# A change to a kernel

A Trainium2 kernel in raw Bass. Each change is traced through the code before it is run; then its result is given, and at the end why.

## The inputs

From the reference program:

~~~python
kernel_name = 'mk_macaron_d1_jaxref_r8_f5e803'
_drawn_inputs = setup_inputs
def setup_inputs(seed: int=0):
    np.random.seed(seed)
    _w = jnp.asarray
    def _L0_attn_setup():
        import jax, jax.numpy as jnp
        import numpy as np
        NUM_HEADS = 16
        EPS = float(jnp.finfo(jnp.float32).eps)
        def rms_norm(x, w):
            ms = jnp.mean(x * x, axis=-1, keepdims=True)
            return x * jax.lax.rsqrt(ms + EPS) * w
        key = jax.random.key(seed)
        k = jax.random.split(key, 5)
        B, N, D = (4, 256, 128)
        Dh = D // NUM_HEADS
        return {'x': jax.random.normal(k[0], (B, N, D), dtype=jnp.float32), 'Wq': jax.random.normal(k[1], (D, D), dtype=jnp.float32) * 0.02, 'Wk': jax.random.normal(k[2], (D, D), dtype=jnp.float32) * 0.02, 'Wv': jax.random.normal(k[3], (D, D), dtype=jnp.float32) * 0.02, 'Wo': jax.random.normal(k[4], (D, D), dtype=jnp.float32) * 0.02, 'qn_w': jnp.ones((Dh,), dtype=jnp.float32), 'kn_w': jnp.ones((Dh,), dtype=jnp.float32)}
    _L0_attn_in = _L0_attn_setup()
    def _L0_ffn_setup():
        import jax, jax.numpy as jnp
        import numpy as np
        K = 2
        key = jax.random.key(seed)
        ks = jax.random.split(key, 7)
        B, S, D, E = (2, 256, 128, 8)
        H = 4 * D
        sd = 1.0 / np.sqrt(D)
        sh = 1.0 / np.sqrt(H)
        return {'x': jax.random.normal(ks[0], (B, S, D), jnp.float32), 'Wr': jax.random.normal(ks[1], (D, E), jnp.float32) * sd, 'br': jax.random.normal(ks[2], (E,), jnp.float32) * sd, 'W1': jax.random.normal(ks[3], (E, D, H), jnp.float32) * sd, 'b1': jax.random.normal(ks[4], (E, H), jnp.float32) * sd, 'W2': jax.random.normal(ks[5], (E, H, D), jnp.float32) * sh, 'b2': jax.random.normal(ks[6], (E, D), jnp.float32) * sh}
    _L0_ffn_in = _L0_ffn_setup()
    _d = {'L0_attn_x': _L0_attn_in['x'], 'L0_attn_Wq': _L0_attn_in['Wq'], 'L0_attn_Wk': _L0_attn_in['Wk'], 'L0_attn_Wv': _L0_attn_in['Wv'], 'L0_attn_Wo': _L0_attn_in['Wo'], 'L0_attn_qn_w': _L0_attn_in['qn_w'], 'L0_attn_kn_w': _L0_attn_in['kn_w'], 'L0_ffn_Wr': _L0_ffn_in['Wr'], 'L0_ffn_br': _L0_ffn_in['br'], 'L0_ffn_W1': _L0_ffn_in['W1'], 'L0_ffn_b1': _L0_ffn_in['b1'], 'L0_ffn_W2': _L0_ffn_in['W2'], 'L0_ffn_b2': _L0_ffn_in['b2']}
    _x0 = _d['L0_attn_x']
    _d['L0_attn_x'] = jax.random.normal(jax.random.fold_in(jax.random.key(seed), 1), (4, 1024, 128), dtype=_x0.dtype)
    del _x0
    return _d
def setup_inputs(seed=0):
    import zlib
    import numpy as np
    out = dict(_drawn_inputs(seed))
    spreads = {'L0_attn_qn_w': (1.0, 0.6), 'L0_attn_kn_w': (1.0, 0.6)}
    factors = {'L0_attn_Wq': 5.068, 'L0_attn_Wk': 4.381, 'L0_attn_Wv': 3.987, 'L0_attn_Wo': 4.207}
    for name, (base, spread) in spreads.items():
        noise = np.random.default_rng([zlib.crc32(name.encode()), seed]).standard_normal(out[name].shape)
        drawn = base * np.exp(spread * noise) if base else spread * noise
        out[name] = jnp.asarray(drawn.astype(out[name].dtype))
    for name, factor in factors.items():
        out[name] = (out[name] * factor).astype(out[name].dtype)
    return out
~~~

## The kernel

This version passes the check below. Parts that the changes do not touch are left out, as marked.

~~~python
from contextlib import ExitStack
import concourse.bass as bass
from concourse import mybir
F32 = mybir.dt.float32
F16 = mybir.dt.float16
I32 = mybir.dt.int32
ALU = mybir.AluOpType
ACT = mybir.ActivationFunctionType
AX = mybir.AxisListType
P = 128
BATCH, N, D = 4, 1024, 128
E, HID = 8, 512
HC = HID // P
TILES = BATCH * N // P
SIZES = ((12, 8, 12), (16, 8, 8))
GROUPS = len(SIZES[0])
GT = max(max(sizes) for sizes in SIZES)
ST = 256
SUB = ST // P
FULL = 2 * TILES * P // ST
NST = FULL + E - 1
ENDS = tuple(tuple(2 * sum(sizes[:g + 1]) * P // ST - (E - 1) for g in range(GROUPS - 1)) + (NST,) for sizes in SIZES)
LEVELS = ((8, 16), (16, 24))
CAP = BATCH * N + ST
ROWS = E * CAP + (NST - FULL) * ST
DUMMY = E * CAP // ST - FULL
NPOS = max(b - a for ends in ENDS for a, b in zip((0,) + ends, ends))
PAD = 16
SEGS = GROUPS * E
# ... lines 30 to 32 left out
WUSED = B2_AT + 1
WSTEP = B2_AT + 4
EPS_LN = 1e-5
XSLOTS = 4
YSLOTS = 12
YOWN = 8
XD = D + 2
NOROW = 1 << 20
BIG = 3e38
class Group:
    def __init__(self, f, g):
        self.f, self.g, self.ph = f, g, GROUPS * f + g
        self.tiles = SIZES[f][g]
        self.start = sum(SIZES[f][:g])
        self.final = g == GROUPS - 1
        self.first = ENDS[f][g - 1] if g else 0
        self.end = ENDS[f][g]
        self.count = self.end - self.first
        assert self.tiles % 4 == 0 and self.tiles <= PAD
        self.quads = range((f * TILES + self.start) // 4, (f * TILES + self.start + self.tiles) // 4)
        self.cols = slice(self.start, self.start + self.tiles)
        self.scattered = 16 * 2 * sum(SIZES[i][g] for i in range(f + 1))
PHASES = [Group(f, g) for f in range(2) for g in range(GROUPS)]
FIRST = PHASES[:GROUPS]
SECOND = PHASES[GROUPS:]
def whole(f, t):
    near, far = LEVELS[f]
    if t < near:
        return ENDS[f][1] + E
    if t < far:
        return 2 * far * P // ST + E - 1 + max(0, FIRST[1].start + FIRST[1].tiles - far if f == 0 else 0)
    return NST
def outs(f, n, k):
    return len(range(k, f * NST + n, YSLOTS))
HEADS = 16
DH = D // HEADS
SCALE = DH ** -0.5
EPS_RMS = 1.1920928955078125e-07
BT = N // P
QUADS = HEADS // 4
SLOTS = 4
KROWS = SLOTS * DH
Q_POW, K_POW = 12, 10
UNSCALE = 2.0 ** -(Q_POW + K_POW)
BLOCKS = 8
VW = 16
PSLOTS = 8
RING = 3
YFREE = 5
NB = BATCH * BLOCKS
MAX_BOUND = 60.0
PARTS = ([range(BT * c, BT * (c + 1)) for c in range(BATCH)], [range(0, 16), range(16, 24), range(24, 28), range(28, 32)])
LOAD_AT = ((27, None, None, None), (28, 32, None, None))
class Plan:
    def __init__(self, blocks, bank, after=None):
        self.blocks = blocks
        keys = list(after.event) if after else []
        self.bank = dict(after.bank) if after else {}
        keys += [(kind, n) for block in blocks for kind, n, step in block if step is not None]
        self.event = {key: i for i, key in enumerate(keys)}
        for i, key in enumerate(keys):
            self.bank.setdefault(key, bank(i, *key))
        self.former = {}
        last = {}
        for i, key in enumerate(keys):
            self.former[key] = last.get(self.bank[key])
            last[self.bank[key]] = i
def turned(t):
    return [("turn_qk", t, 0)]
def project(b):
    items = []
    for t in range(b * BT, (b + 1) * BT, 2):
        items += [("turn_x", t, 0), ("qkv", t, 0), ("qkv", t + 1, 0), ("sums", t, None), ("sums", t + 1, None)]
    return items + [("rsqrt", b, None)]
GATES = {(0, 8): 2, (1, 12): 5}
SOON = 4
CLOSED = 24
EARLY = 5
def sent_by(n):
    return min(n - 1, (4 * n - 49) * 2 // 5)
def combines(tiles):
    return [("combine", t, None) for t in tiles]
def first_batch():
    blocks = [combines(range(4)), [("norm", 0, None)]]
    blocks.append(combines((4, 5)) + [("turn_x", 0, 0), ("qkv", 0, 1)])
    blocks.append(combines((6, 7)) + [("qkv", 1, 0), ("turn_x", 2, 1), ("sums", 0, None), ("sums", 1, None)])
    blocks.append([("norm", 1, None), ("qkv", 2, 0), ("qkv", 3, 1)])
    blocks.append([("turn_x", 4, 0), ("sums", 2, None), ("sums", 3, None), ("qkv", 4, 1)])
    blocks.append([("qkv", 5, 0), ("turn_x", 6, 1), ("sums", 4, None), ("sums", 5, None)])
    blocks.append([("qkv", 6, 0), ("qkv", 7, 1), ("sums", 6, None), ("sums", 7, None)])
    blocks.append([("rsqrt", 0, None), ("split", 0, None)])
    blocks.append([("split", 1, None), ("turn_qk", 0, 0), ("turn_qk", 1, 1)])
    blocks.append([("split", 2, None), ("turn_qk", 2, 1), ("split", 3, None)])
    blocks.append([("turn_qk", 3, 0), ("split", 4, None), ("turn_qk", 4, 1)])
    return [[] for _ in range(NST - len(blocks))] + blocks
def routing(ph):
    quads = PHASES[ph].quads
    items = [("r_turn", quads[0], 0)]
    for q in quads:
        items += [("r_turn", q + 1, 0)] * (q + 1 in quads) + [("router", q, 0)]
    return items + [("pick", ph, None), ("count", ph, 0), ("place", ph, None)]
def fast_plan():
    plan = [[]]
    r, A, B = SECOND[0].quads[0], SECOND[0].ph, SECOND[1].ph
    sums = {0: range(8, 12), 1: range(12, 16)}
    sums.update({K: range(12 + 2 * K, 14 + 2 * K) for K in range(2, 6)})
    sums.update({K: range(18 + K, 19 + K) for K in range(6, 14)})
    norms = {0: 2, 1: 3, 4: 4, 6: 5, 12: 6, 14: 7}
    rnorms = {16: 0, 17: 1, 18: 2, 24: 3, 26: 4, 28: 5, 31: 6}
    for K in range(NB + 4):
        b, k = divmod(K, BLOCKS)
        prep = K < NB and b + 1 < BATCH
        first = BT * (b + 1)
        evac = [("evac_o", K - 1, None)] if 1 <= K <= NB else []
        turn_o = [("turn_o", K - 1, 2)] if 1 <= K <= NB else []
        out = (lambda a, c: ([("turn_a", K - 4, a)], [("wo", K - 4, c)]) if K >= 4 else ([], []))
        chunk = [("norm", norms[K], None)] if K in norms else [("rnorm", rnorms[K], None)] if K in rnorms else []
        add = [combines((i,)) for i in sums.get(K, ())]
        if K == 0:
            items = []
            for t in range(EARLY, BT):
                items += [("split", t, None), ("turn_qk", t, t - EARLY + 1)]
            items += [x for xs in add for x in xs] + chunk
        elif K == 1:
            items = evac + turn_o + [("turn_x", 8, 3), ("qkv", 8, 4)] + add[0] + [("qkv", 9, 5)] + add[1] + add[2]
            items += [("sums", 8, None), ("sums", 9, None)] + add[3] + chunk
        elif K == 2:
            items = evac + turn_o + [("turn_x", 10, 3), ("qkv", 10, 4), ("qkv", 11, 5)] + add[0] + [("turn_x", 12, 6)]
            items += [("sums", 10, None), ("sums", 11, None), ("qkv", 12, 7), ("qkv", 13, 7)] + add[1]
            items += [("sums", 12, None), ("sums", 13, None)]
        elif K == 3:
            items = evac + turn_o + [("turn_x", 14, 3)] + add[0] + [("qkv", 14, 4), ("qkv", 15, 5)] + add[1]
            items += [("sums", 14, None), ("sums", 15, None), ("rsqrt", 1, None)]
        elif prep and k < 4:
            t = first + 2 * k
            turn_a, wo = out(6, 7) if chunk else out(5, 6)
            items = [("turn_x", t, 1)] + evac + turn_o + [("qkv", t, 3), ("qkv", t + 1, 4)] + chunk
            items += turn_a + wo + [x for xs in add for x in xs]
            items += [("sums", t, None), ("sums", t + 1, None)]
            if k == 3:
                items.append(("rsqrt", b + 1, None))
        elif prep:
            t = first + 2 * (k - 4)
            items = evac + [("split", t, None)] + turn_o + [("turn_qk", t, 3)]
            if chunk:
                turn_a, wo = out(4, 5)
                items += turn_a + wo + chunk + [("split", t + 1, None), ("turn_qk", t + 1, 7)] + sum(add, [])
            else:
                turn_a, wo = out(4, 6)
                items += [("split", t + 1, None)] + turn_a + [("turn_qk", t + 1, 5)] + wo + sum(add, [])
        elif K < NB:
            turn_a, wo = out(6, 7) if chunk else out(4, 5)
            items = evac + turn_o + chunk + turn_a + wo
        if K == 20:
            items.append(("r_turn", r, 7))
        if K == 21:
            items.append(("router", r, 7))
        if K == 22:
            items.append(("r_turn", r + 1, 7))
        if K == 23:
            items = items[:1] + [("router", r + 1, 1)] + items[1:]
        if K == 24:
            items = items[:1] + [("r_turn", r + 2, 1)] + items[1:2] + [("router", r + 2, 3)] + items[2:]
        if K == 25:
            items = items[:1] + [("r_turn", r + 3, 1)] + items[1:2] + [("router", r + 3, 3), ("pick", A, None)] + items[2:]
            items += [("count", A, 7), ("place", A, None)]
        if K == 27:
            items.append(("plan", A, None))
        if K == 28:
            items.append(("r_turn", r + 4, 7))
        if K == 29:
            items = items[:2] + [("assign", A, None), ("router", r + 4, 3)] + items[2:] + [("r_turn", r + 5, 6)]
        if K == 30:
            items = items[:1] + [("router", r + 5, 1)] + items[1:2] + [("pick", B, None)] + items[2:]
            items += [("count", B, 7), ("place", B, None)]
        if K >= NB:
            n = K - 4
            turn_o = [(kind, m, 0) for kind, m, _ in turn_o]
            items = evac + turn_o + [("turn_a", n, 0)] * (K == NB) + [("turn_a", n + 1, 0)] * (n + 1 < NB) + [("wo", n, 0)]
        steps = [step for _, _, step in items if step is not None]
        assert steps == sorted(steps), (K, items)
        plan.append(items)
    return plan
def general_plan():
    plan = []
    for b in range(BATCH):
        items = [("norm", 2 * b, None), ("norm", 2 * b + 1, None)] + project(b) if b else []
        for t in range(b * BT if b else EARLY, (b + 1) * BT):
            items += [("split", t, None)] + turned(t)
        if b == 0:
            items += combines(range(BT, TILES))
        items += [("general", b, None)]
        items += [x for t in range(b * BT, (b + 1) * BT) for x in (("turn_a", t, 0), ("wo", t, 0))]
        for G in SECOND[:2]:
            if b == (G.start + G.tiles) // BT:
                items += [("rnorm", n - TILES // 4, None) for n in G.quads] + routing(G.ph)
                if G is SECOND[0]:
                    items += [("plan", G.ph, None), ("assign", G.ph, None)]
        plan.append(items)
    plan[-1].append(("rnorm", SECOND[2].quads[0] - TILES // 4, None))
    return plan
def routes():
    blocks = [routing(0), routing(1)]
    q, r = FIRST[2].quads[0], SECOND[2].quads[0]
    beside = [[[("r_turn", q, 0), ("plan", 1, None)], [("router", q, 0), ("r_turn", q + 1, 0), ("assign", 1, None)],
               [("router", q + 1, 0), ("r_turn", q + 2, 0)], [("router", q + 2, 0), ("pick", 2, None)],
               [("count", 2, 0), ("place", 2, None)], [("plan", 2, None)], [("assign", 2, None)], [], [],
               [("gates", 0, None), ("gates", 1, None)], [("gates", 2, None)]],
              [[("r_turn", r, 0), ("rnorm", 7, None)], [("plan", 4, None), ("router", r, 0)],
               [("r_turn", r + 1, 0), ("assign", 4, None)], [("router", r + 1, 0)], [("pick", 5, None)],
               [("count", 5, 0), ("place", 5, None)], [("plan", 5, None)], [], [("assign", 5, None)], [],
               [("gates", 3, None), ("gates", 4, None)], [], [], [], [("gates", 5, None)]]]
    for f in range(2):
        beside[f] += [[] for _ in range(NST - len(beside[f]))]
    for t in range(CLOSED):
        beside[1][29 + t // 3 if t < 16 else 35 + (t - 16) // 2].append(("close", t, None))
    return blocks + beside[0] + beside[1], beside
PREFIX = Plan(first_batch(), lambda i, kind, n: 7)
FAST = Plan(fast_plan(), lambda i, kind, n: 6 + i % 2 if kind in ("turn_a", "wo") and n >= NB - 4 else 7, PREFIX)
GENERAL = Plan(general_plan(), lambda i, kind, n: 6 + i % 2, PREFIX)
_blocks, BESIDE = routes()
STARTING = sum(step is not None for block in _blocks[:2] for _, _, step in block)
ROUTES = Plan(_blocks, lambda i, kind, n: 7 if i >= STARTING else i % 2)
class Link:
    def __init__(self, eng, sem, at=0):
        self.eng, self.sem, self.at = eng, sem, at
    def __call__(self, ins):
        ins.then_inc(self.sem, 1)
        self.at = self.at + 1
        self.eng.wait_ge(self.sem, self.at)
def build(nc, x_in, wq, wk, wv, wo, qn, kn, wr, br, w1, b1, w2, b2, out):
    xs_dram = nc.dram_tensor("sorted_x", [ROWS, XD], F32).ap()
    y_dram = nc.dram_tensor("chosen_y", [2 * TILES * P, D], F32).ap()
    with ExitStack() as ctx:
        def sb(name, shape, dt=F32):
            return ctx.enter_context(nc.sbuf_tensor(name, shape, dt))
        def sem(name):
            return ctx.enter_context(nc.semaphore(name))
        psum = ctx.enter_context(nc.psum_tensor("psum", [P, 8, 512], F32))
        bank = [psum[:, i, :] for i in range(8)]
        ident = sb("ident", [P, P])
        ones = sb("ones", [P, P])
        before = sb("before", [P, P])
        erow_i = sb("erow_i", [P, E], I32)
        erow = sb("erow", [P, E])
        ecap_i = sb("ecap_i", [P, E], I32)
        ecap = sb("ecap", [P, E])
        etile_i = sb("etile_i", [P, SEGS], I32)
        etile = sb("etile", [P, SEGS])
        pos_i = sb("pos_i", [P, NPOS], I32)
        pos = sb("pos", [P, NPOS])
        estep = sb("estep", [P, SEGS])
        zeros = sb("zeros", [P, SUB, XD])
        token_i = sb("token_i", [P, TILES], I32)
        wr_sb = sb("wr_sb", [P, E])
        br_sb = sb("br_sb", [P, E])
        bias_rows = sb("bias_rows", [E * HC + E, P])
        weights = [sb(f"weights{f}", [P, E * WSTEP]) for f in range(2)]
        w_qkv = sb("w_qkv", [P, 3 * D])
        w_o = sb("w_o", [P, D])
        bias_cols = sb("bias_cols", [P, E * (HC + 1)])
        w_rows = sb("w_rows", [P, 4, D])
        w8 = sb("w8", [P, 3, DH])
        ident_h = sb("ident_h", [P, P], F16)
        wview = [w[:, :].rearrange("p (e s) -> p e s", e=E) for w in weights]
        X = sb("X", [P, TILES, D])
        XN = sb("XN", [P, TILES, XD])
        arena = sb("arena", [P, PSLOTS * 1024])
        at = [0]
        def carve(shape):
            n = 1
            for x in shape[1:]:
                n *= x
            view = arena[:, at[0]:at[0] + n]
            at[0] += n
            assert at[0] <= PSLOTS * 1024
            if len(shape) == 4:
                return view.rearrange("p (a b c) -> p a b c", a=shape[1], b=shape[2])
            return view.rearrange("p (a b) -> p a b", a=shape[1])
# ... lines 312 to 368 left out
        V = sb("V", [P, 2, BT, HEADS, VW])
# ... lines 370 to 397 left out
        dve_alink = sem("dve_alink")
# ... lines 399 to 413 left out
        aux_full = sem("aux_full")
        aux_read = sem("aux_read")
        squared = sem("squared")
        summed = sem("summed")
# ... lines 418 to 457 left out
        LOADS_W = 1 + E
        def full(pl):
            return r_full if pl is ROUTES else aux_full
        def read(pl):
            return r_read if pl is ROUTES else aux_read
        def turned_rows(n):
            if any(n in G.quads for G in SECOND[:2]):
                return own[:, 4 * (n % 2):4 * (n % 2) + 4, :].rearrange("p s d -> p (s d)")
            return xt[:, n % 2, :]
        block = ctx.enter_context(nc.Block())
        def branch(eng, attend):
            eng.wait_ge(bounded, 1)
            far = eng.value_load(unbounded[0:1, 0:1], min_val=0, max_val=1)
            with eng.If(far > 0):
                attend(GENERAL)
            with eng.Else():
                attend(FAST)
        @block.sync
        def _(sp):
            xv = x_in.rearrange("b (n p) d -> p (b n) d", p=P)
            def load_x(g):
                cols = FIRST[g].cols
                sp.dma_start(X[:, cols, :], xv[:, cols, :]).then_inc(x_loaded[g], 16)
            def load_weights(f, sem):
                sp.dma_start(wview[f][:, :, 0:HID], w1.rearrange("e d h -> d e h")).then_inc(sem, 16)
                for e in range(E):
                    sp.dma_start(wview[f][:, e, W2_AT:B1_AT].rearrange("p (c d) -> p c d", c=HC),
                                 w2[e].rearrange("(c p) d -> p c d", p=P)).then_inc(sem, 16)
# ... lines 486 to 492 left out
            sp.dma_start(bias_rows[E * HC:, :], b2).then_inc(b_loaded, 16)
            for i, w in enumerate((wq, wk, wv, wo)):
                sp.dma_start(w_rows[:, i, :], w).then_inc(a_loaded, 16)
            for i, w in enumerate((qn, kn)):
# ... lines 497 to 499 left out
            def part(dram, at):
                return dram[bass.ds(at, ST), :].rearrange("(j p) d -> p j d", p=P)
# ... lines 502 to 504 left out
            def experts(f):
                def load(n):
                    N = f * NST + n
# ... lines 508 to 518 left out
                def fetch(c):
                    tiles = PARTS[f][c]
                    for k in range(YSLOTS):
                        sp.wait_ge(y_out[k], 32 * outs(f, whole(f, tiles[-1]), k))
                    if f == 0 and c >= 2:
                        sp.wait_ge(combined, PARTS[f][c - 2][-1] + 1)
                    at = tiles[0] % (2 * BT) if f == 0 else tiles[0]
                    rows = y_dram[2 * P * tiles[0]:2 * P * (tiles[-1] + 1), :]
                    sp.dma_start(chosen[f][:, at:at + len(tiles), :, :],
                                 rows.rearrange("(t p k) d -> p t k d", p=P, k=2)).then_inc(y_in[f][c], 16)
                def blank_ends():
                    sp.wait_ge(planned, f * GROUPS + GROUPS)
                    for e in range(E):
                        at = sp.value_load(fill_at[0:1, e:e + 1], min_val=0, max_val=E * CAP - ST)
                        sp.dma_start(part(xs_dram, at), blank).then_inc(ends_in, 16)
# ... lines 534 to 546 left out
            def reload(pl):
                sp.wait_ge(combined, TILES)
                if pl is FAST:
                    sp.wait_ge(pv_done, 8 * BLOCKS * (BATCH - 1))
                else:
                    sp.wait_ge(attended, 1)
                load_weights(1, w_again)
# ... lines 554 to 562 left out
        def _(pool):
# ... lines 564 to 585 left out
            def scatter(G):
                pool.wait_ge(routed, G.ph + 1)
                for i in range(G.start, G.start + G.tiles):
                    for k in range(2):
                        pool.indirect_dma_start(xs_dram, bass.IndirectOffsetOnAxis(ap=dest[:, k, i:i + 1], axis=0),
                                                XN[:, i, :], None).then_inc(scattered[G.g], 16)
            def send(f, n):
                N = f * NST + n
                pool.wait_ge(ys_full, N + 1)
                for j in range(SUB):
                    pool.indirect_dma_start(y_dram, bass.IndirectOffsetOnAxis(ap=y_at[:, n, j:j + 1], axis=0),
                                            ys[N % YSLOTS][:, j, :], None, bounds_check=2 * TILES * P - 1,
                                            oob_is_err=False).then_inc(y_out[N % YSLOTS], 16)
            def square(pl, t):
                pool.wait_ge(aux_read, pl.event["qkv", t] + 1)
                if t >= 2:
                    pool.wait_ge(summed, t - 1)
                pool.tensor_tensor(sq[:, t % 2, :], qk[:, t % BT, :], qk[:, t % BT, :], ALU.mult).then_inc(squared, 1)
            def normalise(t, alink):
                heads = qh[:, t % 2, :].rearrange("p (h d) -> p h d", d=DH)
                keys = heads[:, HEADS:, :]
                pool.wait_ge(rs_ready, t // BT + 1)
                if t >= 2:
                    pool.wait_ge(stacked, t - 1)
                alink(pool.tensor_tensor(heads, qk[:, t % BT, :].rearrange("p (h d) -> p h d", d=DH),
                                         rs[:, t % BT, :].unsqueeze(2).to_broadcast([P, 2 * HEADS, DH]), ALU.mult))
                pool.tensor_tensor(keys, keys, w8[:, 2, :].unsqueeze(1).to_broadcast([P, HEADS, DH]), ALU.mult)\
                    .then_inc(normalised, 1)
            def beside(items, pl, alink):
                for kind, n, _ in items:
                    if kind == "sums":
                        square(pl, n)
                    elif kind == "split":
                        normalise(n, alink)
                    elif kind == "place":
                        scatter(PHASES[n])
            def attend(pl, alink):
                for items in pl.blocks:
                    beside(items, pl, alink)
# ... lines 625 to 644 left out
        def _(dve):
            link = Link(dve, dve_link)
            alink = Link(dve, dve_alink)
            def rsqrt(dst, src, tmp, link=link):
                link(dve.tensor_scalar(tmp.bitcast(I32), src.bitcast(I32), 1, None, ALU.logical_shift_right))
                link(dve.tensor_scalar(dst.bitcast(I32), tmp.bitcast(I32), -1.0, float(0x5f3759df), ALU.mult, ALU.add))
                for _ in range(3):
                    link(dve.tensor_tensor(tmp, dst, dst, ALU.mult))
                    link(dve.scalar_tensor_tensor(out=tmp, in0=tmp, scalar=-0.5, in1=src, op0=ALU.mult, op1=ALU.mult))
                    link(dve.scalar_tensor_tensor(out=dst, in0=tmp, scalar=1.5, in1=dst, op0=ALU.add, op1=ALU.mult))
# ... lines 655 to 667 left out
            def wide(ap):
                return ap.unsqueeze(2).to_broadcast([P, ap.shape[1], E])
            def norm_routed(f, tiles, link):
                if f:
                    for G in FIRST:
                        dve.wait_ge(scattered[G.g], 32 * G.tiles)
                layer_norm(tiles, xn_ready, link)
            def pick(ph, link):
                G = PHASES[ph]
                n = G.tiles
                for k, s in enumerate((sc, s2)):
                    e = eq[:, 0, 0:n, :]
                    link(dve.tensor_reduce(mx[k][:, 0:n], s[:, 0:n, :], AX.X, ALU.max))
                    link(dve.tensor_tensor(e, s[:, 0:n, :], wide(mx[k][:, 0:n]), ALU.is_equal))
                    link(dve.tensor_tensor(e, e, erow[:, :].unsqueeze(1).to_broadcast([P, n, E]), ALU.mult))
                    first = fst[:, 0:n] if k else XN[:, G.cols, D + 1]
                    link(dve.tensor_reduce(first, e, AX.X, ALU.max))
                    link(dve.tensor_tensor(oh[:, k, 0:n, :], e, wide(first), ALU.is_equal))
                    if k == 0:
                        link(dve.scalar_tensor_tensor(out=s2[:, 0:n, :], in0=oh[:, 0, 0:n, :], scalar=-BIG,
                                                      in1=sc[:, 0:n, :], op0=ALU.mult, op1=ALU.add))
                dve.tensor_tensor(both[:, 0:n, :], oh[:, 0, 0:n, :], oh[:, 1, 0:n, :], ALU.add).then_inc(picks, 1)
                dve.tensor_tensor(diff[:, G.g, 0:n], mx[1][:, 0:n], mx[0][:, 0:n], ALU.subtract)\
                    .then_inc(diff_ready, 1)
            def gates(G):
                n = G.tiles
                dve.wait_ge(gate_exp, G.ph + 1)
                link(dve.tensor_scalar(den[:, 0:n], e2[:, G.g, 0:n], 1.0, None, ALU.add))
                link(dve.reciprocal(den[:, 0:n], den[:, 0:n]))
                link(dve.tensor_scalar(gate[0][:, G.cols], den[:, 0:n], 0.5, None, ALU.mult))
                link(dve.tensor_tensor(gate[1][:, G.cols], gate[0][:, G.cols], e2[:, G.g, 0:n], ALU.mult))
            def sum_up(buf, src, n, link):
                s = 1
                while s < n:
                    link(dve.tensor_tensor(buf[:, 1 - src, PAD:PAD + n], buf[:, src, PAD:PAD + n],
                                           buf[:, src, PAD - s:PAD + n - s], ALU.add))
                    src, s = 1 - src, 2 * s
                return src
            def place_rows(ph, link):
                G = PHASES[ph]
# ... lines 708 to 718 left out
                ins = dve.tensor_tensor(known[:, 2 + G.g, :], rows[:, n, :], ecap[:, :], ALU.subtract)
                link(ins if G.final else dve.tensor_copy(run[:, 0, PAD, :], rows[:, n, :]))
            def plan_tiles(ph, link):
                G = PHASES[ph]
                J, W = G.g + 1, (G.g + 1) * E
                if G.g == 0:
                    dve.memset(bound[:, 0, :], 0.0)
                else:
                    dve.tensor_scalar(bound_i[:, 0:J - 1, :], known[:, 0:J - 1, :], float(ST - 1), None, ALU.add)
                link(dve.tensor_scalar(bound_i[:, J - 1, :], known[:, 2 + G.g, :], float(ST - 1 if G.final else 0),
                                       None, ALU.add))
                link(dve.tensor_scalar(bound_i[:, 0:J, :], bound_i[:, 0:J, :], ST.bit_length() - 1, None,
# ... lines 731 to 746 left out
                if G.final:
                    link(dve.tensor_tensor(fill_f[:, :], known[:, 2 + G.g, :], ecap[:, :], ALU.add))
                    link(dve.tensor_copy(fill_at[:, :], fill_f[:, :]))
                else:
                    link(dve.tensor_scalar(taken[:, 0:W], starts[:, 0:W], -1.0, float(G.count), ALU.mult, ALU.add))
                    link(dve.tensor_scalar(taken[:, 0:W], taken[:, 0:W], 0.0, None, ALU.max))
# ... lines 753 to 755 left out
            def assign(ph, link):
                G = PHASES[ph]
# ... lines 758 to 774 left out
            def combine(f, t):
                c = [t in tiles for tiles in PARTS[f]].index(True)
                at = t % (2 * BT) if f == 0 else t
                dve.wait_ge(y_in[f][c], 16)
                for k in range(2):
                    ins = dve.scalar_tensor_tensor(out=X[:, t, :], in0=chosen[f][:, at, k, :],
                                                   scalar=gate[k][:, t:t + 1], in1=X[:, t, :],
                                                   op0=ALU.mult, op1=ALU.add)
                    if k == 0:
                        ins.then_inc(half_in, 1)
                        dve.wait_ge(half_in, f * TILES + t + 1)
                    else:
                        ins.then_inc(combined, 1)
            def experts(f):
                def turned(n):
                    N = f * NST + n
                    dve.wait_ge(xs_turned, N + 1)
                    dve.scalar_tensor_tensor(out=y_at[:, n, :], in0=xs[:, N % XSLOTS, :, D + 1],
                                             scalar=code[:, n:n + 1], in1=xs[:, N % XSLOTS, :, D],
                                             op0=ALU.not_equal, op1=ALU.add)
                    dve.tensor_copy(xst[:, N % 2, :], bank[4][:, 0:ST]).then_inc(xst_full, 1)
                def rows(n):
                    N = f * NST + n
                    dve.wait_ge(o_full, N + 1)
                    if N >= YSLOTS:
                        dve.wait_ge(y_out[N % YSLOTS], 32 * (N // YSLOTS))
                    dve.tensor_copy(ys[N % YSLOTS], bank[5][:, 0:ST].rearrange("p (j d) -> p j d", d=D))\
                        .then_inc(ys_full, 1)
# ... lines 803 to 812 left out
            def place_biases(f):
                dve.tensor_copy(wview[f][:, :, B1_AT:B2_AT], bias_cols[:, 0:E * HC].rearrange("p (e c) -> p e c", e=E))
                dve.tensor_copy(wview[f][:, :, B2_AT], bias_cols[:, E * HC:]).then_inc(bias_in, 1)
            def evac_o(pl, K):
                dve.wait_ge(pv_done, 8 * (K + 1))
                if K >= 2:
                    dve.wait_ge(aux_full, pl.event["turn_o", K - 2] + 1)
                dve.tensor_copy(oT[:, K % 2, :], bank[6]).then_inc(ot_full, 1)
            def norm(q, link):
                dve.wait_ge(combined, 4 * (q + 1))
                layer_norm(range(4 * q, 4 * (q + 1)), xnorm, link)
            def sums(t):
                dve.wait_ge(squared, t + 1)
                dve.tensor_reduce(ss[:, t % BT, :], sq[:, t % 2, :].rearrange("p (h d) -> p h d", d=DH),
                                  AX.X, ALU.add).then_inc(summed, 1)
            def rsqrt_qk(b, alink):
                dve.wait_ge(summed, (b + 1) * BT)
                small = 4.0 ** -Q_POW
                alink(dve.tensor_scalar(ss[:, :, :], ss[:, :, :], small / DH, small * EPS_RMS, ALU.mult, ALU.add))
                rsqrt(*(a[:, :, :].rearrange("p t h -> p (t h)") for a in (rs, ss, rst)), alink)
                dve.sem_inc(rs_ready, 1)
            def split(pl, t, alink):
                u = t % 2
                dve.wait_ge(normalised, t + 1)
                if t >= 2:
                    dve.wait_ge(aux_full, pl.event["turn_qk", t - 2] + 1)
                whole = qh[:, u, :].rearrange("p (a h d) -> p a h d", a=2, d=DH)
                def twice(ap):
                    return ap.unsqueeze(2).to_broadcast([P, HEADS, 2, DH])
                q, k = stack[:, u, 0, :, :, :], stack[:, u, 1, :, :, :]
                dve.tensor_copy(q[:, :, 0:2, :], twice(whole[:, 0]))
                alink(dve.tensor_copy(k[:, :, 0:SLOTS:2, :], twice(whole[:, 1])))
                dve.tensor_tensor(q[:, :, 2:4, :], twice(whole[:, 0]), q[:, :, 0:2, :], ALU.subtract)
                dve.tensor_tensor(k[:, :, 1:SLOTS:2, :], twice(whole[:, 1]), k[:, :, 0:SLOTS:2, :],
                                  ALU.subtract).then_inc(stacked, 1)
            def empty(pl, kind, n, link):
                src = bank[pl.bank[kind, n]]
                dve.wait_ge(full(pl), pl.event[kind, n] + 1)
                if kind == "turn_x":
                    ins = dve.tensor_copy(xa[:, :], src[:, 0:2 * P])
                elif kind == "qkv":
                    dve.tensor_copy(qk[:, n % BT, :], src[:, 0:2 * D])
                    ins = dve.tensor_copy(V[:, n // BT % 2, n % BT, :, 0:DH],
                                          src[:, 2 * D:3 * D].rearrange("p (h d) -> p h d", d=DH))
                elif kind == "turn_qk":
                    to = qkT[n // BT % 2][:, :, :, n % BT * P:(n % BT + 1) * P]
                    ins = dve.tensor_scalar(to.bitcast(I32),
                                            src.bitcast(I32).rearrange("p (s h n) -> p s h n", s=2, h=QUADS),
                                            0, None, ALU.logical_shift_right)
                elif kind == "turn_o":
                    half, g = divmod(n, 4)
                    v = src.rearrange("p (t j r) -> p t j r", t=4, j=4)
                    alink(dve.reciprocal(osum[:, :, :], v[:, :, :, DH]))
                    ins = dve.tensor_tensor(
                        att[:, half % 2, :, g * 4 * DH:(g + 1) * 4 * DH].rearrange("p t (j d) -> p t j d", d=DH),
                        v[:, :, :, 0:DH], osum[:, :, :].unsqueeze(3).to_broadcast([P, 4, 4, DH]), ALU.mult)
                elif kind == "turn_a":
                    ins = dve.tensor_copy(aT[:, n % 2, :], src[:, 0:P])
                elif kind == "wo":
                    ins = dve.tensor_tensor(X[:, n, :], src[:, 0:D], X[:, n, :], ALU.add)
                elif kind == "r_turn":
                    if ("router", n - 2) in pl.event:
                        dve.wait_ge(full(pl), pl.event["router", n - 2] + 1)
                    ins = dve.tensor_copy(turned_rows(n), src)
                elif kind == "router":
                    G = next(G for G in PHASES if n in G.quads)
                    q = n - G.quads[0]
                    ins = dve.tensor_tensor(sc[:, 4 * q:4 * q + 4, :],
                                            src[:, 0:4 * E].rearrange("p (t e) -> p t e", e=E),
                                            br_sb[:, :].unsqueeze(1).to_broadcast([P, 4, E]), ALU.add)
                    if n == G.quads[-1]:
                        link(ins)
                        ins = None
                elif kind == "count":
                    G = PHASES[n]
                    k = G.tiles
                    if G.g == 0:
                        dve.tensor_copy(run[:, 0, PAD, :], ecap[:, :])
                    dve.tensor_copy(within[:, 0:k, :], src[:, 0:k * E].rearrange("p (t e) -> p t e", e=E))
                    link(dve.tensor_copy(run[:, 0, PAD + 1:PAD + 1 + k, :],
                                         src[:, k * E:2 * k * E].rearrange("p (t e) -> p t e", e=E)))
                    ins = None
                if ins is None:
                    dve.sem_inc(read(pl), 1)
                else:
                    ins.then_inc(read(pl), 1)
            def general(pl, b):
                links, base = 13, alink.at
                dve.wait_ge(aux_read, pl.event["turn_qk", (b + 1) * BT - 1] + 1)
                with dve.Fori(0, QUADS) as quad:
                    with dve.Fori(0, BT) as i:
                        turn = quad * BT + i
                        at = (turn + b * QUADS * BT) * 4
                        alink.at = turn * links + base
                        dve.tensor_copy(g_k, kT[b % 2][:, bass.ds(quad, 1), :].rearrange("p a n -> p (a n)"))
                        for r in range(4):
                            dve.tensor_copy(g_v[:, :, r, :],
                                            V[:, b % 2, :, bass.ds(quad * 4 + r, 1), :].rearrange("p c a v -> p c (a v)"))
                        alink(dve.tensor_copy(g_q, qT[b % 2][:, bass.ds(quad, 1), bass.ds(i * P, P)]
                                              .rearrange("p a n -> p (a n)")))
                        dve.sem_inc(g_ready, 1)
                        for r in range(4):
                            dve.wait_ge(g_scores, at + (r + 1))
                            alink(dve.tensor_reduce(g_max, psum[:, 0:2, :].rearrange("p b n -> p (b n)"), AX.X, ALU.max,
                                                    negate=True))
                            dve.tensor_scalar(g_max, g_max, g_scale[:, 0:1], None, ALU.mult).then_inc(g_maxed, 1)
                            dve.wait_ge(g_turned, at + (r + 1))
                            dve.tensor_copy(g_pt, psum[:, 2:4, :].rearrange("p b n -> p (b n)")).then_inc(g_copied, 1)
                            dve.wait_ge(g_out, at + (r + 1))
                            alink(dve.reciprocal(osum[:, 0, 0:1], bank[4][:, DH:DH + 1]))
                            alink(dve.tensor_scalar(
                                att8[:, bass.ds(i, 1), bass.ds(quad * (4 * DH) + r * DH, DH)]
                                .rearrange("p a n -> p (a n)"),
                                bank[4][:, 0:DH], osum[:, 0, 0:1], None, ALU.mult))
                alink.at = base + QUADS * BT * links
                dve.sem_inc(g_done, 1)
            def aside(pl, items, link):
                for kind, n, step in items:
                    if step is not None:
                        empty(pl, kind, n, link)
                    elif kind == "evac_o":
                        evac_o(pl, n)
                    elif kind == "norm":
                        norm(n, link)
                    elif kind == "sums":
                        sums(n)
                    elif kind == "rsqrt":
                        rsqrt_qk(n, link)
                    elif kind == "split":
                        split(pl, n, link)
                    elif kind == "general":
                        general(pl, n)
                    elif kind == "combine":
                        combine(0, n)
                    elif kind == "rnorm":
                        norm_routed(1, range(4 * n, 4 * (n + 1)), link)
                    elif kind == "pick":
                        pick(n, link)
                    elif kind == "place":
                        place_rows(n, link)
                    elif kind == "plan":
                        plan_tiles(n, link)
                    elif kind == "assign":
                        assign(n, link)
                    elif kind == "gates":
                        gates(PHASES[n])
                    elif kind == "close":
                        combine(1, n)
            def attend(pl):
                alink.at = 0
                dve.wait_ge(w_full, NST)
                for items in pl.blocks:
                    aside(pl, items, alink)
                dve.wait_ge(aux_read, len(pl.event))
                dve.sem_inc(attended, 1)
            dve.memset(bank[6], 0.0)
            dve.wait_ge(r_loaded, 16 * 2)
            for buf in (run, ends):
                dve.memset(buf[:, :, 0:PAD], 0.0)
            for g in range(GROUPS):
                dve.wait_ge(x_loaded[g], 16)
                if g == 0:
                    dve.wait_ge(consts, 4)
                norm_routed(0, range(TILES)[FIRST[g].cols], link)
                if g < 2:
                    aside(ROUTES, ROUTES.blocks[g], link)
                if g == 1:
                    plan_tiles(0, link)
                    assign(0, link)
            dve.wait_ge(consts, 5)
            dve.tensor_copy(ident_h[:, :], ident[:, :])
            dve.wait_ge(a_loaded, 16 * 6)
            link(dve.tensor_tensor(w8[:, 2, :], w8[:, 0, :], w8[:, 1, :], ALU.mult))
            link(dve.tensor_scalar(w8[:, 2, :], w8[:, 2, :], SCALE, None, ALU.mult))
            link(dve.tensor_reduce(reach[:, :], w8[:, 2, :], AX.X, ALU.max, apply_absolute_value=True))
            dve.tensor_scalar(unbounded[:, :], reach[:, :], MAX_BOUND / DH, None, ALU.is_gt).then_inc(bounded, 1)
            link(dve.tensor_scalar(power[:, :].bitcast(I32), reach[:, :].bitcast(I32), 23, 23,
                                   ALU.logical_shift_right, ALU.logical_shift_left))
            link(dve.tensor_scalar(power[:, :], power[:, :], 0.25, 1.0, ALU.mult, ALU.max))
            link(dve.tensor_scalar(inverse[:, :].bitcast(I32), power[:, :].bitcast(I32), -1.0, float(0x7F000000),
                                   ALU.mult, ALU.add))
            link(dve.tensor_scalar(w8[:, 2, :], w8[:, 2, :], inverse[:, 0:1], 2.0 ** (K_POW - Q_POW), ALU.mult, ALU.mult))
            link(dve.tensor_scalar(g_scale[:, :], power[:, :], UNSCALE, None, ALU.mult))
            dve.wait_ge(w_turned, 1)
            dve.tensor_copy(w_qkv[:, :], bank[6][:, 0:3 * D])
            dve.tensor_copy(w_o[:, :], bank[6][:, 3 * D:4 * D]).then_inc(w_copied, 1)
            dve.wait_ge(bias_t, 1)
            link(dve.tensor_copy(bias_cols[:, :], bank[7][:, 0:E * (HC + 1)]))
            place_biases(0)
            experts(0)
            branch(dve, attend)
            dve.wait_ge(w_again, 16 * (1 + E))
            place_biases(1)
            experts(1)
            for t in range(CLOSED, TILES):
                combine(1, t)
        @block.scalar
        def _(act):
            def gate(G):
                act.wait_ge(diff_ready, G.ph + 1)
                act.activation(e2[:, G.g, 0:G.tiles], diff[:, G.g, 0:G.tiles], ACT.Exp).then_inc(gate_exp, 1)
            def experts(f):
                def fetch(n):
                    N = f * NST + n
                    for G in PHASES[f * GROUPS:(f + 1) * GROUPS]:
                        if n == G.first:
                            act.wait_ge(planned, G.ph + 1)
                    at = act.value_load(w_at[0:1, n:n + 1], min_val=0, max_val=(E - 1) * WSTEP)
                    if N >= 2:
                        act.wait_ge(yt_full, N - 1)
                    act.activation(wbuf[:, N % 2, 0:WUSED], weights[f][:, bass.ds(at, WUSED)], ACT.Copy)\
                        .then_inc(w_full, 1)
                fetch(0)
                for n in range(NST):
                    N = f * NST + n
                    for c in range(HC):
                        act.wait_ge(h_full, N * HC + c + 1)
                        act.activation(hid[:, N % 2, c, :], bank[c][:, 0:ST], ACT.Relu,
                                       bias=wbuf[:, N % 2, B1_AT + c:B1_AT + c + 1]).then_inc(relu_done, 1)
                    if n + 1 < NST:
                        fetch(n + 1)
                    act.wait_ge(y_full, N + 1)
                    act.activation(yt[:, N % 2, :], bank[6][:, 0:ST], ACT.Identity,
                                   bias=wbuf[:, N % 2, B2_AT:B2_AT + 1]).then_inc(yt_full, 1)
                    if (f, n) in GATES:
                        gate(PHASES[GATES[f, n]])
            def attend(pl):
                if pl is GENERAL:
                    with act.Fori(0, NB * 2 * BT) as n:
                        act.wait_ge(g_maxed, n + 1)
                        act.activation(g_p, psum[:, 0:2, :].rearrange("p b n -> p (b n)"), ACT.Exp,
                                       bias=g_max, scale=g_scale[:, 0:1]).then_inc(g_exp, 1)
                    return
                for u in range(2 * BT * NB):
                    act.wait_ge(scores_full, u + 1)
                    if u >= PSLOTS:
                        act.wait_ge(pv_done, (u - PSLOTS) // 2 + 1)
                    if u == YFREE:
                        for k in range(YOWN, YSLOTS):
                            act.wait_ge(y_out[k], 32 * outs(0, NST, k))
                    at = 2 * (u % RING)
                    act.activation(probs[:, u % PSLOTS, :], psum[:, at:at + 2, :].rearrange("p b n -> p (b n)"),
                                   ACT.Exp, scale=UNSCALE).then_inc(exp_done, 1)
            act.wait_ge(w_loaded, 16 * LOADS_W)
            act.wait_ge(bias_in, 1)
            for G in FIRST[:2]:
# ... lines 1059 to 1066 left out
        def _(pe):
            def experts(f):
                def turn(n):
                    N = f * NST + n
                    pe.wait_ge(xs_in[N % XSLOTS], 16 * (N // XSLOTS + 1))
                    if N:
                        pe.wait_ge(xst_full, N)
                    for j in range(SUB):
                        mm = pe.transpose(bank[4][:, j * P:(j + 1) * P], xs[:, N % XSLOTS, j, 0:D], ident[:, :])
                    mm.then_inc(xs_turned, 1)
                def back(n):
                    N = f * NST + n
                    pe.wait_ge(yt_full, N + 1)
                    if N:
                        pe.wait_ge(ys_full, N)
                    for j in range(SUB):
                        mm = pe.transpose(bank[5][:, j * P:(j + 1) * P], yt[:, N % 2, j * P:(j + 1) * P],
                                          ident[:, :])
                    mm.then_inc(o_full, 1)
                turn(0)
                for n in range(NST):
                    N = f * NST + n
# ... lines 1089 to 1097 left out
                    elif f:
                        pe.wait_ge(attended, 1)
                    else:
                        pe.wait_ge(bias_in, 1)
                    fills(ROUTES, BESIDE[f][n])
# ... lines 1103 to 1112 left out
            def fill(pl, kind, n):
                former = pl.former[kind, n]
                dst = bank[pl.bank[kind, n]]
                if former is not None:
                    pe.wait_ge(read(pl), former + 1)
                if kind == "turn_x":
# ... lines 1119 to 1121 left out
                elif kind == "qkv":
                    pe.wait_ge(aux_read, pl.event["turn_x", n - n % 2] + 1)
                    mm = pe.matmul(dst[:, 0:3 * D], xa[:, n % 2 * P:(n % 2 + 1) * P], w_qkv[:, :],
                                   start=True, stop=True)
                elif kind == "turn_qk":
                    pe.wait_ge(stacked, n + 1)
                    flat = stack[:, n % 2, :, :, :, :].rearrange("p a h s d -> p (a h s d)")
                    for j in range(2 * QUADS):
                        mm = pe.transpose(dst.bitcast(F16)[:, j * P:(j + 1) * P], flat[:, j * P:(j + 1) * P],
                                          ident_h[:, :])
                elif kind == "turn_o":
                    pe.wait_ge(ot_full, n + 1)
                    for j in range(4):
                        mm = pe.transpose(dst[:, j * P:(j + 1) * P], oT[:, n % 2, j * P:(j + 1) * P], ident[:, :])
                elif kind == "turn_a":
                    if pl is FAST:
                        pe.wait_ge(aux_read, pl.event["turn_o", n - n % 4 + 3] + 1)
                    else:
                        pe.wait_ge(g_done, n // BT + 1)
                    mm = pe.transpose(dst[:, 0:P], att8[:, n % 8, :], ident[:, :])
                elif kind == "wo":
                    pe.wait_ge(aux_read, pl.event["turn_a", n] + 1)
                    mm = pe.matmul(dst[:, 0:D], aT[:, n % 2, :], w_o[:, :], start=True, stop=True)
                elif kind == "r_turn":
# ... lines 1146 to 1148 left out
                elif kind == "router":
                    pe.wait_ge(read(pl), pl.event["r_turn", n] + 1)
                    rows = turned_rows(n)
                    for j in range(4):
# ... lines 1153 to 1176 left out
            def values(K, c):
                b, k = divmod(K, BLOCKS)
                g = k % 4
                if c == 0 and K:
                    pe.wait_ge(ot_full, K)
                pe.wait_ge(exp_done, 16 * K + 2 * c + 2)
                for j in range(4):
                    u = 2 * c + j // 2
                    mm = pe.matmul(bank[6][32 * j:32 * j + VW, :], V[:, b % 2, c, 4 * g + j, :],
                                   probs[:, u % PSLOTS, j % 2 * 512:(j % 2 + 1) * 512],
                                   start=(c == 0), stop=(c == BT - 1))
                mm.then_inc(pv_done, 1)
            def fills(pl, block, at=None):
                for kind, n, step in block:
                    if step is not None and (at is None or step == at):
                        fill(pl, kind, n)
            def general(b):
# ... lines 1194 to 1213 left out
            def attend(pl):
                if pl is GENERAL:
                    for items in pl.blocks:
                        for kind, n, step in items:
                            if kind == "general":
                                general(n)
                            elif step is not None:
                                fill(pl, kind, n)
                    return
                fills(pl, pl.blocks[0])
                LAG = 2
                for K in range(NB):
                    k = K % BLOCKS
                    if k == 0 and K:
                        pe.wait_ge(aux_read, pl.event["turn_qk", (K // BLOCKS + 1) * BT - 1] + 1)
                    for c in range(BT):
                        if K == 0:
                            pe.wait_ge(aux_read, pl.event["turn_qk", max(c, EARLY - 1)] + 1)
                        scores(K, c)
                        s = BT * K + c - LAG
                        if s >= 0:
                            values(s // BT, s % BT)
                        fills(pl, pl.blocks[K + 1], c)
                    if K == NB - 1:
                        for c in range(BT - LAG, BT):
                            values(K, c)
                for K in range(NB, NB + 4):
                    fills(pl, pl.blocks[K + 1])
            pe.wait_ge(consts, 4)
# ... lines 1243 to 1253 left out
            experts(0)
            pe.wait_ge(aux_read, len(PREFIX.event))
            for _ in range(8):
                pe.matmul(bank[7][:, 0:P], ident[:, :], ident[:, :], start=True, stop=True)
            branch(pe, attend)
            experts(1)
_INS = ['L0_attn_x', 'L0_attn_Wq', 'L0_attn_Wk', 'L0_attn_Wv', 'L0_attn_Wo', 'L0_attn_qn_w', 'L0_attn_kn_w',
        'L0_ffn_Wr', 'L0_ffn_br', 'L0_ffn_W1', 'L0_ffn_b1', 'L0_ffn_W2', 'L0_ffn_b2']
def kernel(**inputs):
# ... lines 1263 to 1268 left out
    for name in _INS:
        a = _np.ascontiguousarray(inputs[name])
        arrays[f"in_{name}_dram"] = a
        args.append(nc.dram_tensor(f"in_{name}_dram", a.shape, _mybir.dt.from_np(a.dtype), kind="ExternalInput").ap())
    out = nc.dram_tensor("out_0_dram", (BATCH, N, D), F32, kind="ExternalOutput").ap()
# ... lines 1274 to 1277 left out
~~~

## The check

Each version is built for the chip and then run in the instruction-level simulator with its race detector on. The run must end, and the outputs must be finite and agree with the reference within bounds. A version can fail by a data race, a semaphore race, a deadlock, NaN or inf, wrong values, a read of memory that it has not written, or a refusal by the build. The simulator fills memory that was never written with NaN and refuses most reads of bytes that still belong to an earlier tile.

## Change 1, to the kernel above

~~~diff
--- before.py
+++ after.py
@@ -181,8 +181,9 @@
                 turn_a, wo = out(4, 6)
                 items += [("split", t + 1, None)] + turn_a + [("turn_qk", t + 1, 5)] + wo + sum(add, [])
         elif K < NB:
-            turn_a, wo = out(6, 7) if chunk else out(4, 5)
-            items = evac + turn_o + chunk + turn_a + wo
+            late = K == NB - 1
+            turn_a, wo = out(6, 7) if chunk and not late else out(4, 5)
+            items = evac + turn_o + chunk * (not late) + turn_a + wo + chunk * late
         if K == 20:
             items.append(("r_turn", r, 7))
         if K == 21:
@@ -945,6 +946,8 @@
                     elif kind == "combine":
                         combine(0, n)
                     elif kind == "rnorm":
+                        if ("wo", 4 * n + 3) in pl.event:
+                            dve.wait_ge(aux_read, pl.event["wo", 4 * n + 3] + 1)
                         norm_routed(1, range(4 * n, 4 * (n + 1)), link)
                     elif kind == "pick":
                         pick(n, link)
~~~

### Trace

1. The hunks.
   - Hunk 1 (`fast_plan`): sets `late = K == NB - 1`, true at K=31 only. There the `turn_a` and `wo` steps change from 6, 7 to 4, 5, and `chunk` moves behind `wo`. It touches bank 7, `att8`, `aT` and X tile 27.
   - Hunk 2 (`aside`, kind "rnorm"): adds a DVE wait on `aux_read` for event `("wo", 4n+3)` when the plan holds that key.

2. List contents. `chunk * (not late)` and `chunk * late` multiply a list by a bool, so each gives zero or one copy.
   - K=31: `rnorms[31]=6`, so the items are evac_o 30, turn_o 30 (step 2), turn_a 27 (4), wo 27 (5), rnorm 6.
   - K=30: no chunk, `out(4, 5)` as before. The later edits insert around `items[:1]` and `items[1:2]`, and those two items are unchanged.
   - K=28: chunk present and not late, so `out(6, 7)` as before.
   - `steps == sorted(steps)` at K=31 is 2, 4, 5, which holds.

3. Do the event numbers or banks shift? `Plan` lists only keys with `step is not None`; rnorm has None. The order turn_o 30, turn_a 27, wo 27 is unchanged, so each `event`, `former` and alternating bank is too. Tile 27 is below NB-4=28, so it stays on bank 7.

4. Can the earlier PE fills at c=4 and c=5 block the machine?
   - c=1: `values(30, 7)` completes `pv_done` 248 = 8·31, which meets `evac_o(30)`.
   - c=2: `values(31, 0)` waits `ot_full` 31, which that evac gives. Then turn_o 30 fills bank 7.
   - c=4: turn_a 27 waits for turn_o 30 to be read. DVE does that next, with no rnorm in between. It also waits `turn_o` 27 (27-3+3), issued in block K=28.
   - c=5: wo 27 waits for turn_a 27 to be read. DVE empties it directly after turn_o 30. No cycle.

5. Is the data of turn_a 27 intact at c=4? It reads `att8` slot 27%8=3, in half 0. turn_o 30 has half 7, so it writes half 1, slots 4 to 7. `aT` slot 1 was last read by wo 25. DVE emptied that product in block K=29, so the PE matmul had finished. The slot is free.

6. Does the new DVE wait ever ask for an event that DVE has yet to issue itself? wo n is emptied at K=n+4.
   - rnorm 0, 1, 2 at K=16, 17, 18 need wo 3, 7, 11, from K=7, 11, 15.
   - rnorm 3 at K=24 needs wo 15 from K=19. rnorm 4 at K=26 needs wo 19 from K=23. rnorm 5 at K=28 needs wo 23 from K=27.
   - rnorm 6 at K=31 needs wo 27, now earlier in the same block. With the chunk in its former place this wait would have hung; the move removes that.

7. GENERAL plan. Group 3 (16 tiles) is met at b=2: rnorm 0 to 3 need up to wo 15, from b=1. Group 4 is met at b=3: rnorm 4, 5 need up to wo 23, from b=2. The appended rnorm 6 follows all of b=3, wo 27 included. Each wait is satisfiable. rnorm 7 runs under ROUTES, which has no "wo" keys, so the test skips it.

8. Is the awaited value sound? `empty` increments `aux_read` once per non-None item, in plan order, starting after PREFIX. `Plan(..., PREFIX)` starts its keys with PREFIX's, so event+1 is the count after that item. The printed increments all come from DVE, through `read(pl)`, so nothing else could meet the wait.

9. Is X tile 27 safe to read right after its update? `ins = dve.tensor_tensor(X[:, n, :], src[:, 0:D], X[:, n, :], ALU.add)` carries `ins.then_inc(read(pl), 1)`. The Trainium skill's page on VectorE says the DRAIN does not make a same-engine read-after-write safe and that a semaphore does. The added wait is exactly on that increment. Tiles 24 to 26 have earlier event numbers and are covered too.

10. Values. In the former order rnorm 6 normalised tile 27 before wo 27 had been added at K=31, which looks like an omitted contribution in 128 tokens' FFN input that the check tolerated. Now the normalised row includes attention, as a residual followed by a norm needs. That moves toward the reference.

11. Neighbours. After rnorm 6 comes block K=32 with evac_o 31. PE's tail waits there through `ot_full`, so the delay costs time only. `layer_norm` is left out; its calls keep their arguments and relative order, and `xn_ready` keeps its sequence. `norm_routed` waits on FIRST scatters, and the same wait stood there already.

12. Weighing. No fault is found. The riskiest new access is the read of X tile 27 straight behind its DVE write, closed by `dve.wait_ge(aux_read, pl.event["wo", 4 * n + 3] + 1)`. The expected result is a clean run with agreeing values.

Verdict before the run: it passes the check (chance of passing: 93 in 100).

### Result

The version passed the check. It also gave the right result on a Trainium2 chip.

## Why change 1 passed

A near version failed with a data race:

~~~text
RaceCondition: Single-core race (core 0)
READ(X) without proper synchronization with prior op WRITE(X) which is DVE instruction #1425, but this READ is only synchronized with DVE instructions through #1424.
Prior Instruction I-8010 : DVE TensorTensor wait:S[aux_full]>=181 out=[dt.float32@X_set+3456:[[4096, 128], [1, 128]]] in=[dt.float32@psum_set+3584:[[4096, 128], [1, 128]], dt.float32@X_set+3456:[[4096, 128], [1, 128]]] op=AluOpType.add  update:S[aux_read]++1
Current Instruction I-8017 : DVE BNStats out=[dt.float32@stats_set+18:[[96, 128], [1, 6]]] in=[dt.float32@X_set+3456:[[4096, 128], [1, 128]]]  update:S[dve_alink]++1
~~~

From that version to this one:

~~~diff
--- before.py
+++ after.py
@@ -947,4 +947,6 @@
                         combine(0, n)
                     elif kind == "rnorm":
+                        if ("wo", 4 * n + 3) in pl.event:
+                            dve.wait_ge(aux_read, pl.event["wo", 4 * n + 3] + 1)
                         norm_routed(1, range(4 * n, 4 * (n + 1)), link)
                     elif kind == "pick":
~~~

The most exposed access is the `layer_norm` read of X tile 27 in rnorm 6. Block K=31 now runs turn_o 30, turn_a 27, wo 27, then rnorm 6, so DVE adds into `X[:, 27, :]` and reads it soon after on the same engine. The guard is `dve.wait_ge(aux_read, pl.event["wo", 4 * n + 3] + 1)`: with n=6 it waits for the increment carried by that very add.

The near version lacks only this conditional wait. Its message names the pair: I-8010 writes `X_set+3456` (27·128) from `psum_set+3584` (7·512, bank 7), and the BNStats I-8017 reads `X_set+3456`. The read was synchronized only through DVE #1424, while the add is #1425. The wait on `aux_full` before the add covers earlier DVE work, since PE had itself waited on `aux_read` for turn_a 27, but not the add.

The message reports the missing synchronization, and the Trainium skill's VectorE page gives the rule: the DRAIN does not make a same-engine read-after-write safe, and a semaphore does.

The kernel before the change had no such pair, because rnorm 6 stood before wo 27. At K=28, rnorm 5 follows `alink(dve.reciprocal(osum[:, :, :], v[:, :, :, DH]))`, whose wait comes after wo 23. The new waits cannot hang, because every awaited wo precedes its rnorm in the DVE order.

The trace in hindsight. The forecast was right. Step 9 decided it: it set the add into tile 27 against the read that follows it and closed the pair with the semaphore that the add increments. Steps 6 and 7 closed the hang risk for both plans; steps 4 and 5 closed the earlier PE fills. Recounted: `pv_done` 248, `att8` slot 3, `aT` slot 1, and wo 27 ahead of rnorm 6 all hold. Step 10 correctly found that the former order normalised tile 27 before its wo add; that the old check tolerated this follows from its pass, and the size of the error is not printed. Step 11 rested on the left-out `layer_norm`. The pass and the chip run settle that doubt for this case.

To carry over. When a reorder puts a VectorE read straight behind the VectorE write of the same bytes, look for a wait on that write's own increment, and check that the write comes earlier in the engine's stream under every plan that reaches the wait.
